# A change to a kernel

A Trainium2 kernel in Tile for eight cores. Each change is traced through the code before it is run; then its result is given, and at the end why.

## The reference

~~~python
import numpy as np
import jax
import jax.numpy as jnp
def _softmax(x, axis=-1):
    return jax.nn.softmax(x, axis=axis)
def _gelu(x):
    return jax.nn.gelu(x, approximate=True)
def _silu(x):
    return jax.nn.silu(x)
def _sigmoid(x):
    return jax.nn.sigmoid(x)
def _layernorm(x, axis=-1, eps=1e-05):
    m = jnp.mean(x, axis=axis, keepdims=True)
    v = jnp.var(x, axis=axis, keepdims=True)
    return (x - m) / jnp.sqrt(v + eps)
def _scatter_add(tgt, idx, src, axis=0):
    return tgt.at[idx].add(src)
def _segment_sum(src, seg, n):
    return jax.ops.segment_sum(src, seg, n)
kernel_name = 'mk_adj_resnorm_d1_adj_r2_fb550d'
def setup_float32(seed: int=0):
    np.random.seed(seed)
    _w = jnp.asarray
    def _rec_inputs():
        import jax
        import jax.numpy as jnp
        _gk = jax.random.key(0)
        x = 7.22e-05 + 1 * jax.random.normal(jax.random.fold_in(_gk, 1), (2048, 512), jnp.float32)
        _w = (1.0 + jnp.arange(2048, dtype=jnp.float32)) ** (-0.5)
        _w = _w / _w.mean()
        _pij = jnp.clip(0.000976562 * _w[:, None] * _w[None, :], 0.0, 1.0)
        _a = jax.random.uniform(jax.random.fold_in(_gk, 2), (2048, 2048)) < _pij
        _a = jnp.logical_or(_a, jnp.swapaxes(_a, -1, -2))
        _a = jnp.logical_or(_a, jnp.eye(2048, dtype=bool))
        _af = _a.astype(jnp.float32)
        _d = jnp.maximum(_af.sum(-1), 1.0) ** (-0.5)
        _af = _af * _d[..., :, None] * _d[..., None, :]
        adj = _af
        return (x, adj)
    x, adj = _rec_inputs()
    def _L0_gnn_setup():
        import jax, jax.numpy as jnp
        import numpy as np
        N = 4096
        D = 512
        def adjacent_mat(adj):
            adj = adj + jnp.eye(adj.shape[0], dtype=adj.dtype)
            deg = jnp.sum(adj, axis=1)
            dinv = jnp.where(deg > 0, deg ** (-0.5), 0.0).astype(adj.dtype)
            return dinv[:, None] * adj * dinv[None, :]
        key = jax.random.key(0)
        k1, k2 = jax.random.split(key)
        x = jax.random.normal(k1, (N, D), dtype=jnp.float32)
        Coefficient2 = 1e-08 * jnp.ones((N, N), dtype=jnp.float32)
        A = jax.random.uniform(k2, (N, N), dtype=jnp.float32)
        return {'x': x, 'Coefficient2': Coefficient2, 'A': A}
    _L0_gnn_all = _L0_gnn_setup()
    _L0_gnn_in = {k: v for k, v in _L0_gnn_all.items() if k in ()}
    del _L0_gnn_all
    return {'x': x, 'adj': adj}
def reference_float32(x, adj):
    import jax
    import jax.numpy as jnp
    def _L0_gnn_ref(x, Coefficient2, A):
        import jax, jax.numpy as jnp
        import numpy as np
        N = 4096
        D = 512
        def adjacent_mat(adj):
            adj = adj + jnp.eye(adj.shape[0], dtype=adj.dtype)
            deg = jnp.sum(adj, axis=1)
            dinv = jnp.where(deg > 0, deg ** (-0.5), 0.0).astype(adj.dtype)
            return dinv[:, None] * adj * dinv[None, :]
        A_c = jax.lax.stop_gradient(A)
        adj = adjacent_mat((A_c + A_c.T) * 0.5)
        y = Coefficient2 @ adj
        y = y @ x
        return y
    x = _layernorm(x + _L0_gnn_ref(x, adj, adj), axis=-1)
    return x
_drawn_inputs = setup_float32
def setup_float32(seed=0):
    import zlib
    import numpy as np
    out = dict(_drawn_inputs(seed))
    spreads = {}
    factors = {}
    for name, (base, spread) in spreads.items():
        noise = np.random.default_rng([zlib.crc32(name.encode()), seed]).standard_normal(out[name].shape)
        drawn = base * np.exp(spread * noise) if base else spread * noise
        out[name] = jnp.asarray(drawn.astype(out[name].dtype))
    for name, factor in factors.items():
        out[name] = (out[name] * factor).astype(out[name].dtype)
    return out
def setup_inputs():
    return {k: jnp.asarray(v).astype(jnp.bfloat16) for k, v in setup_float32(0).items()}
def reference(**inputs):
    out = reference_float32(**{k: v.astype(jnp.float32) for k, v in inputs.items()})
    return jax.tree.map(lambda v: v.astype(jnp.bfloat16), out)
~~~

## The kernel

This version passes the check below.

~~~python
import concourse.bass as bass
import concourse.tile as tile
from concourse import libnrt, mybir
from concourse.masks import make_identity
BF = mybir.dt.bfloat16
F32 = mybir.dt.float32
ALU = mybir.AluOpType
ACTF = mybir.ActivationFunctionType
AX = mybir.AxisListType
ET = mybir.EngineType
N, D, R, P, M = 2048, 512, 256, 128, 2
H = D // 2
G = [list(range(8))]
SYNC = mybir.DependencyInfo(mybir.DependencyClass.Sync, mybir.DependencyReason.DATA)
def input_shard_spec():
    return {"adj": (("core_a", "core_b", "hbm"), None)}
def kernel(tc, ins, outs):
    nc = tc.nc
    x, adj, out = ins["x"], ins["adj"], outs[0]
    with (
        tc.sbuf_pool(name="sbuf", bufs=1) as sb,
        tc.psum_pool(name="pst", bufs=4) as pst,
        tc.psum_pool(name="ps", bufs=1) as ps,
    ):
        T = lambda shape, dt, name: sb.tile(shape, dt, name=name)
        xp = [[T([P, 8, H], BF, f"x{h}{m}") for m in range(M)] for h in range(2)]
        ar = [T([P, N], BF, f"ar{m}") for m in range(M)]
        ac = [T([P, 8, R], BF, f"ac{m}") for m in range(M)]
        at = [T([P, 8, R], BF, f"at{m}") for m in range(M)]
        s = [T([P, 8, R], BF, f"s{m}") for m in range(M)]
        sd = [[T([P, R], BF, f"sd{m}{r}") for r in range(8)] for m in range(M)]
        NP = 26
        part = T([P, NP], F32, "part")
        pall = T([P, 8, NP], F32, "pall")
        w = [[T([P, H], BF, f"w{m}{h}") for h in range(2)] for m in range(M)]
        wall = [[T([P, 8, H], BF, f"wall{m}{h}") for h in range(2)] for m in range(M)]
        oa = T([P, D], BF, "oa")
        oalla = T([P, 8, D], BF, "oalla")
        ob = [T([P, H], BF, f"ob{b}") for b in range(2)]
        oallb = T([P, 8, D], BF, "oallb")
        xv = x[:, :].rearrange("(r m p) d -> m p r d", p=P, m=M)
        shared = [pall[:]] + [a[:] for a in ac] + [wall[m][h][:] for m in range(M) for h in range(2)]
        shared += [oalla[:]] + [oallb[:]]
        with (
            tc.collective(replica_groups=G, shared_outs=shared, sems=12) as cc,
            tc.manual_schedule(engines={ET.PE, ET.DVE, ET.Activation, ET.SP, ET.Pool}),
        ):
            def gather(dst, src, i):
                inc = cc.remote_dma_broadcast_einops(dst, src, remote_sem=cc.sems[i], repeat="R p f -> S p R f")
                cc.wait_inc(cc.sems[i], inc, acquire=[dst])
            def swap(m):
                inc = cc.remote_dma_broadcast_einops(
                    ac[m][:],
                    ar[m][:].rearrange("p (s f) -> p s f", s=8),
                    remote_sem=cc.sems[5 + m],
                    rearrange="R p S f -> S p R f",
                )
                trig = cc.triggers[-1]
                cc.wait_inc(cc.sems[5 + m], inc, acquire=[ac[m][:]])
                return trig
            def loadx(h, m, r0, r1):
                return nc.sync.dma_start(out=xp[h][m][:, r0:r1, :], in_=xv[m][:, r0:r1, h * H : (h + 1) * H])
            def after(inst, dep):
                tc.add_manual_dep(inst.ins, dep.ins.name, SYNC, reason="order of the DMA queue")
            PIECES = [(0, 0, 1024), (0, 1024, 2048), (1, 0, 1024), (1, 1024, 1536), (1, 1536, 2048)]
            for m, c0, c1 in PIECES:
                nc.sync.dma_start(out=ar[m][:, c0:c1], in_=adj[m * P : (m + 1) * P, c0:c1])
            dz = T([P, 512], BF, "dz")
            nc.vector.memset(dz[:], 0.0)
            ones = T([P, 1], BF, "ones")
            nc.vector.memset(ones[:], 1.0)
            eps = T([P, 1], F32, "eps")
            nc.vector.memset(eps[:], 1e-5)
            warm = T([P, 1], F32, "warm")
            nc.scalar.activation(warm[:], eps[:], ACTF.Sqrt)
            ident = T([P, P], BF, "ident")
            make_identity(nc, ident[:])
            z = [[None, None], [None, None]]
            z[0] = [ps.tile([P, 512], F32, name=f"z0{m}", tag=f"z0{m}") for m in range(M)]
            dps = ps.tile([P, 512], F32, name="dps", tag="dps")
            def dummy(n, cols=512):
                for _ in range(n):
                    nc.tensor.matmul(dps[:, 0:cols], dz[:, 0:P], dz[:, 0:cols], start=True, stop=True)
            cp = ps.tile([P, M, 16], F32, name="cp", tag="cp")
            junk = T([P, 1024], BF, "junk")
            pts = [[pst.tile([P, 4, R], BF, name="pt", tag="pt") for hf in range(2)] for m in range(M)]
            def colsum(m, k0, k1):
                for k in range(k0, k1):
                    nc.tensor.matmul(
                        cp[:, m, k : k + 1], ar[m][:, k * P : (k + 1) * P], ones[:], start=True, stop=True
                    )
            def transp(m, k0, k1, par):
                for k in range(k0, k1):
                    if k % 2 in par:
                        nc.tensor.transpose(
                            pts[k % 2][k // 8][:, k // 2 % 4, m * P : (m + 1) * P],
                            ar[m][:, k * P : (k + 1) * P],
                            ident[:],
                        )
            def rowsum(m, c0, mid, c1, j):
                i = min(j, 1)
                if c1 > mid:
                    nc.scalar.activation(
                        junk[:, 0 : c1 - mid], ar[m][:, mid:c1], ACTF.Copy, accum_out=part[:, 19 + 5 * m + i : 20 + 5 * m + i]
                    )
                half = (mid - c0) // 2
                jv = T([P, half], F32, f"jv{m}{j}")
                return nc.vector.scalar_tensor_tensor(
                    jv[:],
                    ar[m][:, c0 : c0 + half],
                    0.0,
                    ar[m][:, c0 + half : mid],
                    ALU.add,
                    ALU.add,
                    accum_out=part[:, 16 + 5 * m + j : 17 + 5 * m + j],
                )
            nc.vector.memset(part[:], 0.0)
            pid_a = nc.scalar.partition_id()
            pid_p = nc.gpsimd.partition_id()
            colsum(0, 0, 8)
            transp(0, 0, 8, (0, 1))
            rowsum(0, 0, 512, 1024, 0)
            colsum(0, 8, 16)
            transp(0, 8, 16, (0, 1))
            rowsum(0, 1024, 1536, 2048, 1)
            g0 = nc.vector.tensor_copy(part[:, 0:16], cp[:, 0, :])
            colsum(1, 0, 8)
            rowsum(1, 0, 640, 1024, 0)
            colsum(1, 8, 12)
            g1 = rowsum(1, 1024, 1536, 1536, 1)
            colsum(1, 12, 16)
            rowsum(1, 1536, 1920, 2048, 2)
            nc.vector.tensor_tensor(part[:, 0:16], part[:, 0:16], cp[:, 1, :], ALU.add)
            transp(1, 0, 16, (0,))
            transp(1, 0, 16, (1,))
            swap(0)
            gather(pall[:], part[:], 0)
            after(loadx(0, 0, 0, 3), g0)
            after(loadx(0, 0, 3, 8), g1)
            dummy(2)
            cpd = ps.tile([P, 512], F32, name="cpd", tag="cp")
            nc.tensor.matmul(cpd[:], dz[:, 0:P], dz[:], start=True, stop=True)
            def add(m, r0, r1):
                q = slice(r0, r1)
                a = pts[m][0][:, q, :] if r1 <= 4 else at[m][:, q, :]
                eng = nc.gpsimd if (m, r0) in ((0, 6), (1, 4)) else nc.vector
                return eng.tensor_tensor(s[m][:, q, :], a, ac[m][:, q, :], ALU.add)
            def copy_at(m, r0, r1):
                nc.scalar.copy(at[m][:, r0:r1, :], pts[m][r0 // 4][:, r0 % 4 : r0 % 4 + r1 - r0, :])
            ga = add(0, 0, 4)
            after(swap(1), ga)
            for q in [(0, 1, 0, 2), (0, 1, 2, 5), (0, 1, 5, 8), (1, 0, 0, 4), (1, 0, 4, 8), (1, 1, 0, 4), (1, 1, 4, 8)]:
                l = loadx(*q)
                if q == (0, 1, 0, 2):
                    after(l, ga)
            copy_at(0, 4, 8)
            add(0, 6, 8)
            csum = T([P, 16], F32, "csum")
            rsum = T([P, 8, M], F32, "rsum")
            deg = T([P, 16], F32, "deg")
            msk = T([P, 16], mybir.dt.uint32, "msk")
            sq = T([P, 16], F32, "sq")
            dinv = T([P, 8, M], F32, "dinv")
            nc.vector.memset(dinv[:], 0.0)
            nc.vector.reduce_sum(csum[:], pall[:, :, 0:16].rearrange("p r k -> p k r"), AX.X)
            nc.vector.reduce_sum(rsum[:], pall[:, :, 16:26].rearrange("p r (m c) -> p r m c", m=M), AX.X)
            nc.vector.scalar_tensor_tensor(
                deg[:], csum[:], 2.0, rsum[:].rearrange("p r m -> p (r m)"), ALU.add, ALU.add
            )
            nc.scalar.activation(sq[:], deg[:], ACTF.Sqrt)
            nc.vector.tensor_single_scalar(msk[:], deg[:], 0.0, ALU.is_gt)
            add(0, 4, 5)
            nc.vector.reciprocal(sq[:], sq[:])
            nc.vector.copy_predicated(dinv[:].rearrange("p r m -> p (r m)"), msk[:], sq[:])
            copy_at(1, 4, 8)
            dmy = T([P, M], F32, "dmy")
            c2 = T([P, M], F32, "c2")
            V, A = nc.vector, nc.scalar
            nc.gpsimd.tensor_copy(dmy[:], dinv[:, bass.ds(pid_p, 1), :].rearrange("p o m -> p (o m)"))
            nc.gpsimd.tensor_tensor(c2[:], dmy[:], dmy[:], ALU.mult)
            nc.gpsimd.tensor_scalar_mul(c2[:], c2[:], 2.0)
            add(1, 4, 6)
            v = [[T([P, H], F32, f"v{m}{h}") for h in range(2)] for m in range(M)]
            def own(m, h):
                nc.gpsimd.tensor_scalar_mul(
                    v[m][h][:], xp[h][m][:, bass.ds(pid_p, 1), :].rearrange("p o f -> p (o f)"), c2[:, m : m + 1]
                )
            def scale(eng, m, r):
                d = dinv[:, r, m : m + 1]
                if eng is nc.scalar:
                    nc.scalar.mul(sd[m][r][:], s[m][:, r, :], d)
                else:
                    nc.vector.tensor_scalar_mul(sd[m][r][:], s[m][:, r, :], d)
            scale(V, 0, 0)
            scale(V, 0, 1)
            scale(A, 0, 2)
            scale(V, 0, 3)
            scale(A, 0, 4)
            add(0, 5, 6)
            scale(V, 0, 7)
            scale(V, 0, 5)
            scale(A, 0, 6)
            add(1, 0, 2)
            add(1, 2, 4)
            scale(V, 1, 0)
            scale(A, 1, 1)
            scale(V, 1, 2)
            scale(A, 1, 3)
            scale(V, 1, 4)
            scale(A, 1, 5)
            add(1, 6, 8)
            scale(V, 1, 6)
            scale(A, 1, 7)
            copy_at(0, 0, 4)
            copy_at(1, 0, 4)
            own(0, 0)
            own(1, 0)
            def mm1(z, m, h, mm, r0):
                for r in range(r0, r0 + 4):
                    nc.tensor.matmul(
                        z[:, 0:H],
                        sd[mm][r][:, m * P : (m + 1) * P],
                        xp[h][mm][:, r, :],
                        start=(mm == 0 and r == 0),
                        stop=(mm == 1 and r == 7),
                    )
            def evac(z, m, h):
                nc.vector.scalar_tensor_tensor(
                    w[m][h][:], z[:, 0:H], dmy[:, m : m + 1], v[m][h][:], ALU.mult, ALU.add
                )
                gather(wall[m][h][:], w[m][h][:], 1 + 2 * h + m)
            for mm in range(M):
                for r in range(8):
                    for m in range(M):
                        nc.tensor.matmul(
                            z[0][m][:, 0:H],
                            sd[mm][r][:, m * P : (m + 1) * P],
                            xp[0][mm][:, r, :],
                            start=(mm == 0 and r == 0),
                            stop=(mm == 1 and r == 7),
                        )
            for m in range(M):
                evac(z[0][m], m, 0)
            for m in range(M):
                own(m, 1)
            z[1] = [pst.tile([P, 512], F32, name=f"z1{m}", tag="pt") for m in range(M)]
            for m, i in ((0, 0), (1, 0), (0, 1), (1, 1), (0, 2), (0, 3), (1, 2), (1, 3)):
                mm1(z[1][m], m, 1, i // 2, i % 2 * 4)
                if i == 3:
                    evac(z[1][m], m, 1)
            for m in range(M):
                for h in range(2):
                    nc.gpsimd.memset(w[m][h][:, 0:1], 0.0)
            xown = lambda h, m: xp[h][m][:, bass.ds(pid_a, 1), :].rearrange("p o f -> p (o f)")
            ya = [dps[:, 0:H], cpd[:, 0:H]]
            yb = [ps.tile([P, H], F32, name=f"yb{b}", tag=f"z0{b}") for b in range(2)]
            KS = [(mm, r) for mm in range(M) for r in range(8)]
            def finish(st, tag, meanwhile=lambda mv: None):
                mv = T([P, 2], F32, f"mv{tag}")
                sd_ = T([P, 1], F32, f"std{tag}")
                rs = T([P, 1], F32, f"rs{tag}")
                nc.vector.bn_aggr(mv[:], st[:])
                nc.scalar.activation(sd_[:], mv[:, 1:2], ACTF.Sqrt, bias=eps[:])
                meanwhile(mv)
                nc.vector.reciprocal(rs[:], sd_[:])
                return mv, rs
            for h in range(2):
                nc.scalar.copy(ya[h], xown(h, 0))
            for b in range(2):
                for h in range(2):
                    nc.scalar.copy(yb[b][h * 64 : h * 64 + 64, :], xown(h, 1)[b * 64 : b * 64 + 64, :])
            def tile_b(b, ks):
                for i in ks:
                    mm, r = KS[i]
                    for h in range(2):
                        nc.tensor.matmul(
                            yb[b][h * 64 : h * 64 + 64, :],
                            at[mm][:, r, P + b * 64 : P + b * 64 + 64],
                            wall[mm][h][:, r, :],
                            start=False,
                            stop=(i == 15),
                            skip_group_check=True,
                            tile_position=(0, 64 * h),
                        )
            EARLY = 1
            sta = T([P, 2, 6], F32, "sta")
            for h in range(2):
                for i, (mm, r) in enumerate(KS):
                    if (h, i) == (1, 8):
                        tile_b(0, range(EARLY))
                    nc.tensor.matmul(
                        ya[h],
                        at[mm][:, r, 0:P],
                        wall[mm][h][:, r, :],
                        start=False,
                        stop=(i == 15),
                        skip_group_check=True,
                    )
                nc.vector.bn_stats(sta[:, h, :], ya[h])
            yca = T([P, H], F32, "yca")
            mv, rs = finish(
                sta, "a", lambda mv: nc.vector.tensor_scalar(yca[:], ya[0], mv[:, 0:1], None, ALU.subtract)
            )
            nc.scalar.mul(oa[:, 0:H], yca[:], rs[:])
            nc.vector.tensor_scalar(oa[:, H:D], ya[1], mv[:, 0:1], rs[:], ALU.subtract, ALU.mult)
            nc.scalar.dma_start(out=out[0:P, :], in_=oa[:])
            for b in range(2):
                tile_b(b, range(0 if b else EARLY, 16))
                stb = T([P, 2, 6], F32, f"stb{b}")
                nc.vector.bn_stats(stb[:, 0, :], yb[b][:])
                nc.vector.tensor_copy(stb[0:64, 1, :], stb[64:128, 0, :])
                nc.vector.tensor_copy(stb[64:128, 1, :], stb[0:64, 0, :])
                C = 128
                yc = T([P, C], F32, f"yc{b}")
                mv, rs = finish(
                    stb,
                    f"b{b}",
                    lambda mv: nc.vector.tensor_scalar(yc[:], yb[b][:, 0:C], mv[:, 0:1], None, ALU.subtract),
                )
                nc.scalar.mul(ob[b][:, 0:C], yc[:], rs[:])
                nc.vector.tensor_scalar(ob[b][:, C:H], yb[b][:, C:H], mv[:, 0:1], rs[:], ALU.subtract, ALU.mult)
            ov = out[:, :].rearrange("(r q) d -> q r d", r=8)
            SEM = [7, 8, 9, 10, 11, 0, 5, 6]
            steps = []
            for h in range(2):
                q = slice(h * H, (h + 1) * H)
                steps.append((ov[0:P, :, q], oalla[:, :, q], [(oalla[:, :, q], oa[:, q])]))
            for b in range(2):
                q = slice(b * 64, b * 64 + 64)
                parts = [(oallb[q, :, h * H : (h + 1) * H], ob[b][h * 64 : h * 64 + 64, :]) for h in range(2)]
                steps.append((ov[P + b * 64 : P + b * 64 + 64], oallb[q], parts))
            for arm in tc.SwitchCoreId([ET.Pool, ET.SP]):
                base = arm.logical - arm.logical % 8
                ph = lambda r: libnrt.logical_to_physical_core_id(base + r, arm.node_id_4)
                mask = lambda r: libnrt.get_dma_mask_from_physical(ph(r), ph(0))
                near = [r for r in range(1, 8) if bin(mask(r)).count("1") == 16]
                far = [r for r in range(1, 8) if r not in near]
                dst = libnrt.PhysicalAddress.from_phys(ph(0), arm.node_id_4)
                r = arm.logical - base
                for i, (_, _, parts) in enumerate(steps if r else []):
                    for every, own in parts:
                        cc.remote_dma(
                            every[:, r, :],
                            own,
                            remote_sem=cc.sems[SEM[2 * i + (r in far)]],
                            pid=dst.pnc,
                            routing_id=dst.rid,
                            dma_engine_mask=mask(r),
                        )
                if r == 0:
                    for i, (view, every, parts) in enumerate(steps):
                        if i >= 2:
                            for h, (_, own) in enumerate(parts):
                                q = P + 64 * (i - 2)
                                nc.gpsimd.dma_start(out=out[q : q + 64, h * H : (h + 1) * H], in_=own)
                        for g, grp in enumerate((near, far)):
                            total = len(parts) * sum(bin(mask(r)).count("1") for r in grp)
                            cc.wait_inc(cc.sems[SEM[2 * i + g]], total, acquire=[every[:, r, :] for r in grp])
                            todo = list(grp)
                            while todo:
                                r0 = r1 = todo.pop(0)
                                while todo and todo[0] == r1 + 1:
                                    r1 = todo.pop(0)
                                nc.sync.dma_start(out=view[:, r0 : r1 + 1, :], in_=every[:, r0 : r1 + 1, :])
~~~

## The check

Each version is built for the chip and then run in the instruction-level simulator with its race detector on. The run must end, and the outputs must be finite and agree with the reference within bounds. A version can fail by a data race, a semaphore race, a deadlock, NaN or inf, wrong values, a read of memory that it has not written, or a refusal by the build. The simulator fills memory that was never written with NaN and refuses most reads of bytes that still belong to an earlier tile. Tile gives a tile its slot at its first write; tiles of one tag take their slots in the order in which the code first writes them, while other ready work may be reordered; a deadlock over slots is found when the kernel is built.

## Change 1, to the kernel above

~~~diff
--- before.py
+++ after.py
@@ -252,8 +252,10 @@
                 for h in range(2):
                     nc.gpsimd.memset(w[m][h][:, 0:1], 0.0)
             xown = lambda h, m: xp[h][m][:, bass.ds(pid_a, 1), :].rearrange("p o f -> p (o f)")
-            ya = [dps[:, 0:H], cpd[:, 0:H]]
-            yb = [ps.tile([P, H], F32, name=f"yb{b}", tag=f"z0{b}") for b in range(2)]
+            C = 128
+            spare = [pst.tile([P, C], F32, name=f"spare{i}", tag="pt") for i in range(4)]
+            ya = [[dps[:, 0:H]], [cpd[:, 0:C], spare[2][:]]]
+            yb = [[ps.tile([P, C], F32, name=f"yb{b}", tag=f"z0{b}"), spare[3 - 3 * b]] for b in range(2)]
             KS = [(mm, r) for mm in range(M) for r in range(8)]
             def finish(st, tag, meanwhile=lambda mv: None):
                 mv = T([P, 2], F32, f"mv{tag}")
@@ -264,61 +266,82 @@
                 meanwhile(mv)
                 nc.vector.reciprocal(rs[:], sd_[:])
                 return mv, rs
-            for h in range(2):
-                nc.scalar.copy(ya[h], xown(h, 0))
-            for b in range(2):
+            nc.scalar.copy(ya[0][0], xown(0, 0))
+            for c in range(2):
+                nc.scalar.copy(ya[1][c], xown(1, 0)[:, c * C : (c + 1) * C])
+            def fill_b(b, c):
                 for h in range(2):
-                    nc.scalar.copy(yb[b][h * 64 : h * 64 + 64, :], xown(h, 1)[b * 64 : b * 64 + 64, :])
-            def tile_b(b, ks):
+                    nc.scalar.copy(
+                        yb[b][c][h * 64 : h * 64 + 64, :], xown(h, 1)[b * 64 : b * 64 + 64, c * C : (c + 1) * C]
+                    )
+            for b, c in ((0, 0), (1, 0), (0, 1)):
+                fill_b(b, c)
+            def tile_b(b, c, ks):
                 for i in ks:
                     mm, r = KS[i]
                     for h in range(2):
                         nc.tensor.matmul(
-                            yb[b][h * 64 : h * 64 + 64, :],
+                            yb[b][c][h * 64 : h * 64 + 64, :],
                             at[mm][:, r, P + b * 64 : P + b * 64 + 64],
-                            wall[mm][h][:, r, :],
+                            wall[mm][h][:, r, c * C : (c + 1) * C],
                             start=False,
                             stop=(i == 15),
                             skip_group_check=True,
                             tile_position=(0, 64 * h),
                         )
+            def tile_a(h, c, ks):
+                cols = slice(0, H) if h == 0 else slice(c * C, (c + 1) * C)
+                for i in ks:
+                    mm, r = KS[i]
+                    step = P if (h, i) < (1, 8) else 64
+                    for p in range(0, P, step):
+                        nc.tensor.matmul(
+                            ya[h][c][p : p + step, :],
+                            at[mm][:, r, p : p + step],
+                            wall[mm][h][:, r, cols],
+                            start=False,
+                            stop=(i == 15),
+                            skip_group_check=True,
+                            **({"tile_position": (0, p)} if step < P else {}),
+                        )
             EARLY = 1
-            sta = T([P, 2, 6], F32, "sta")
-            for h in range(2):
-                for i, (mm, r) in enumerate(KS):
-                    if (h, i) == (1, 8):
-                        tile_b(0, range(EARLY))
-                    nc.tensor.matmul(
-                        ya[h],
-                        at[mm][:, r, 0:P],
-                        wall[mm][h][:, r, :],
-                        start=False,
-                        stop=(i == 15),
-                        skip_group_check=True,
-                    )
-                nc.vector.bn_stats(sta[:, h, :], ya[h])
+            sta = T([P, 4, 6], F32, "sta")
+            tile_a(0, 0, range(16))
+            for c in range(2):
+                nc.vector.bn_stats(sta[:, c, :], ya[0][0][:, c * C : (c + 1) * C])
+            for c in range(2):
+                tile_a(1, c, range(8))
+            nc.tensor.matmul(yb[1][1][:], dz[:, 0:P], dz[:, 0:C], start=True, stop=True)
+            fill_b(1, 1)
+            tile_b(0, 0, range(EARLY))
+            for c in range(2):
+                tile_a(1, c, range(8, 16))
+                nc.vector.bn_stats(sta[:, 2 + c, :], ya[1][c])
             yca = T([P, H], F32, "yca")
             mv, rs = finish(
-                sta, "a", lambda mv: nc.vector.tensor_scalar(yca[:], ya[0], mv[:, 0:1], None, ALU.subtract)
+                sta, "a", lambda mv: nc.vector.tensor_scalar(yca[:], ya[0][0], mv[:, 0:1], None, ALU.subtract)
             )
             nc.scalar.mul(oa[:, 0:H], yca[:], rs[:])
-            nc.vector.tensor_scalar(oa[:, H:D], ya[1], mv[:, 0:1], rs[:], ALU.subtract, ALU.mult)
+            for c in range(2):
+                nc.vector.tensor_scalar(
+                    oa[:, H + c * C : H + (c + 1) * C], ya[1][c], mv[:, 0:1], rs[:], ALU.subtract, ALU.mult
+                )
             nc.scalar.dma_start(out=out[0:P, :], in_=oa[:])
             for b in range(2):
-                tile_b(b, range(0 if b else EARLY, 16))
-                stb = T([P, 2, 6], F32, f"stb{b}")
-                nc.vector.bn_stats(stb[:, 0, :], yb[b][:])
-                nc.vector.tensor_copy(stb[0:64, 1, :], stb[64:128, 0, :])
-                nc.vector.tensor_copy(stb[64:128, 1, :], stb[0:64, 0, :])
-                C = 128
+                stb = T([P, 4, 6], F32, f"stb{b}")
+                for c in range(2):
+                    tile_b(b, c, range(EARLY if (b, c) == (0, 0) else 0, 16))
+                    nc.vector.bn_stats(stb[:, c, :], yb[b][c][:])
+                nc.vector.tensor_copy(stb[0:64, 2:4, :], stb[64:128, 0:2, :])
+                nc.vector.tensor_copy(stb[64:128, 2:4, :], stb[0:64, 0:2, :])
                 yc = T([P, C], F32, f"yc{b}")
                 mv, rs = finish(
                     stb,
                     f"b{b}",
-                    lambda mv: nc.vector.tensor_scalar(yc[:], yb[b][:, 0:C], mv[:, 0:1], None, ALU.subtract),
+                    lambda mv: nc.vector.tensor_scalar(yc[:], yb[b][0][:], mv[:, 0:1], None, ALU.subtract),
                 )
                 nc.scalar.mul(ob[b][:, 0:C], yc[:], rs[:])
-                nc.vector.tensor_scalar(ob[b][:, C:H], yb[b][:, C:H], mv[:, 0:1], rs[:], ALU.subtract, ALU.mult)
+                nc.vector.tensor_scalar(ob[b][:, C:H], yb[b][1][:], mv[:, 0:1], rs[:], ALU.subtract, ALU.mult)
             ov = out[:, :].rearrange("(r q) d -> q r d", r=8)
             SEM = [7, 8, 9, 10, 11, 0, 5, 6]
             steps = []
~~~

### Trace

1. The diff, hunk by hunk.
 - Hunk 1: `C = 128` moves up. Four `spare` tiles [P,128] F32 join tag `pt` (pool `pst`, bufs=4). `ya[1]` splits into `cpd[:, 0:C]` and `spare[2]`. `yb[b]` becomes a tile of tag `z0b` plus `spare[3 - 3 * b]`, so spare[3] for b=0 and spare[0] for b=1.
 - Hunk 2, seeding: `nc.scalar.copy` fills `ya[1]` and the `yb` tiles in 128-column pieces; `fill_b(1, 1)` is put off.
 - Hunk 2, products: `tile_b` and `tile_a` take a column half; `tile_a` uses 64-column tiles from (h,i)=(1,8) on. One zero matmul with `start=True` is put on `yb[1][1]`.
 - Hunk 2, statistics: `sta` and `stb` grow to [P,4,6]; the outputs are written in halves.

2. PSUM space. `ps` holds tags z00, z01, dps and cp, one bank each; `pst` holds four. That makes 8 banks of 8. A spare takes 512 bytes, padded to one bank, so no bank is added. spare[1] is never written and gets no slot.

3. Could tag `pt` run out of slots? First writes come in this order: pts[0][0], pts[1][0], pts[0][1], pts[1][1], z1[0], z1[1], spare[2], spare[3], spare[0]. The pts tiles end with the four `copy_at` calls, and the z1 tiles with `evac(z[1][m], m, 1)`. All of these precede the spare fills in the code. Three live spares fit in four slots. The zero matmul on spare[0] stands behind `tile_a(1, c, range(8))`, which needs wall[0][1], itself produced by the evacuation of z1[0]. No cycle appears.

4. Could ACT and PE wait on each other? `fill_b(1, 1)` waits for the zero matmul. That matmul waits on PE behind products of the walls, which come from DVE evacuations and remote broadcasts. The ACT fills before it wait on evacuations and `xp` only. `tile_b(1, 1, ...)` reads spare[0] after the fill. The chain runs one way.

5. Loop coverage. `tile_a(0, 0, range(16))`: i=0 and i=15 both have (0,i) < (1,8), so step 128 and `cols` 0:256, matching `ya[0][0]` of width 256. `tile_a(1, 1, range(8))`: step 128, cols 128:256, output spare[2] of width 128. At i=8, step 64: p=0 and p=64, stationary `at[mm][:, r, 64:128]`, output partitions 64:128, `tile_position` (0,64). The output start matches the column tile. K is 128 in both, so these are column tiles on disjoint partitions, not different row tiles. Each of 16 indices runs once per half; tile_b (0,0) does i=0 early and 1 to 15 later.

6. Statistics. Four equal groups of 128 give the row of 512. For tile b, partitions 0:64 hold columns 0:256 in groups 0 and 1; `stb[0:64, 2:4, :]` takes the other half from partitions 64:128, and the reverse copy does the same. Both copies read groups 0:2, which the copies never write. All four groups are written before `bn_aggr`.

7. Seeds and written-bits: will each `start=False` product add to its ScalarE seed? The Trainium skill's PSUM page says ScalarE writes leave the bits alone, and a matmul without `first_mm` overwrites where the bit is clear.
 - dps and cpd: the 512-column zero matmuls set every column over 128 partitions. Closed.
 - yb[b][0] in z0b: the z products wrote columns 0:256 with a start; the tile uses 0:128. Closed.
 - yb[1][1] = spare[0]: the zero matmul sets columns 0:128, then the fill writes the seed. Closed in whatever bank it lands.
 - spare[2] and spare[3]: no matmul precedes their fills. Their bits are whatever the bank's last user left.

8. Which bank do spare[2] and spare[3] get? In the z1 banks, columns 0:256 have set bits, since `mm1` starts there and writes `z[:, 0:H]`. In a bank last used by pts, the last TensorE writes were bf16 transposes. The same PSUM page says such a transpose clears the bank's bits and does not set them on its own outputs.

9. Run the slots with the first-write rule in rotation: pts[0][0]=0, pts[1][0]=1, pts[0][1]=2, pts[1][1]=3, z1[0]=0, z1[1]=1, spare[2]=2, spare[3]=3, spare[0]=0. Both unprimed spares then sit in transpose banks, and the one primed spare sits in a bank that needed no priming. The indices 2, 3 and 0 suit slots dealt at the `tile()` calls: spare[0] and spare[1] on 2 and 3, spare[2] and spare[3] on 0 and 1. Slots are not given then.

10. Does another choice of free slot close it? If z1 takes the slots freed first (`copy_at(0, 4, 8)` and `copy_at(1, 4, 8)`, slots 2 and 3), oldest-free order gives spare[2] and spare[3] slots 0 and 1, again transpose banks. Only an allocator that prefers the z1 slots again puts both on set bits. The printed lines do not fix that choice.

11. Effect on a transpose bank: the first product i=0 into spare[2] overwrites the `xown(1, 0)` seed in columns 384:512, and later products add to it. The residual x is lost there; tile b=0 loses the second 128 columns of each half through spare[3]. The adjacency term carries `Coefficient2` = adj, so it is finite, and layernorm then yields finite but different rows.

12. Weighing: shapes, column tiles, statistics and waits hold. The exposed access is the `start=False` product on spare[2] and spare[3], whose seed survives only if those tiles reuse the z1 banks. Slots dealt by first write, in rotation or oldest first, place them on transpose banks with clear bits. The forecast is finite wrong values, with real doubt from the allocator's choice.

Verdict before the run: it gives wrong values (chance of passing: 42 in 100).

### Result

The version gave wrong values.

~~~text
AssertionError: relative error 3.940830e-01 > 2e-2
assert 0.39408303997357086 < 0.02
~~~

## Trying a fix

Steps 7 to 11 found it: `spare[2]` and `spare[3]` start on transpose banks with clear bits, so product i=0 overwrites their seeds. The lost x explains an error of 0.394 against 2e-2. Both need a zero `start=True` matmul before their fills, as `spare[0]` has.

~~~diff
--- before.py
+++ after.py
@@ -267,4 +267,6 @@
                 nc.vector.reciprocal(rs[:], sd_[:])
                 return mv, rs
+            for i in (2, 3):
+                nc.tensor.matmul(spare[i][:], dz[:, 0:P], dz[:, 0:C], start=True, stop=True)
             nc.scalar.copy(ya[0][0], xown(0, 0))
             for c in range(2):
~~~

The two matmuls set the bits of columns 0:128 over 128 partitions in whichever banks the spares get, and the ScalarE fills follow them. First writes keep the order spare[2], spare[3], spare[0], and no bank is added. On PE they stand after all z1 products, whose evacuations need nothing later, so no deadlock appears. What remains is a second numeric fault hidden behind 0.394, which the rest of the trace makes unlikely. Chance of passing: 92 in 100.

The patched version passed the check.

The pass confirms that at least one seed was lost to clear bits. Neither run shows that both tiles "start on transpose banks": the message names no tile, and only one may have missed the z1 banks. The patch cures the fault whatever slots they get, though the patched version was not run on a chip. The fills of `spare[2]` and `spare[3]` now also wait for the two zero matmuls, which stand behind the z1 products on PE.

## Why change 1 failed

The rule is in the Trainium skill's PSUM page: ScalarE writes neither set nor clear the written-bits, and a matmul without the first flag overwrites where a bit is clear. The kernel before the change seeded only `dps`, `cpd` and the `z0` banks, whose seeded columns ordinary matmuls had written. By that page a trn2 chip loses a seed on clear bits too.

The trace in hindsight. The forecast was right. Steps 7 and 8 decided it: no matmul primes `spare[2]` or `spare[3]`, and a bf16 transpose leaves bits clear. Step 4 is false in "wait on evacuations and `xp` only": the fill of `ya[0][0]` also follows the `dummy(2)` matmuls, the fill of `ya[1][0]` follows the zero matmul on `cpd`, and the `spare` fills need a freed `pt` slot. Its conclusion of no cycle stands. Steps 9 and 10 rested on a guess at the slot order, which no printed line fixes. The failure and the pass of the patched version together settle that at least one unprimed tile missed the z1 banks; which one is not shown.

To carry over. When a change seeds a new PSUM tile by ScalarE and accumulates with `start=False`, check that the bits of those columns are set: that a matmul wrote the columns and that no later `start=True` matmul on other columns of the bank, or bf16 transpose into it, cleared them. Count slots by first writes; a bank last used by bf16 transposes has clear bits on the quadrants they wrote. Where the slot is not fixed by the printed lines, a zero `start=True` matmul over the tile before the fill sets them in any bank.
